# A change to a kernel

A Trainium2 kernel in Tile for eight cores. Each change is traced through the code before it is run; then its result is given, and at the end why.

## The inputs

From the reference program:

~~~python
kernel_name = 'mk_seq_postln_d2_jaxref_r8_2f73bf'
~~~

The reference program's inputs, by name, type and shape, before any split over the cores:

~~~text
L0_attn_x: bfloat16 [4, 1024, 128]
L0_attn_w_qkv: bfloat16 [128, 384]
L0_attn_b_qkv: bfloat16 [384]
L0_attn_w_proj: bfloat16 [128, 128]
L0_attn_b_proj: bfloat16 [128]
L0_ffn_Wr: bfloat16 [128, 8]
L0_ffn_br: bfloat16 [8]
L0_ffn_W1: bfloat16 [8, 128, 512]
L0_ffn_b1: bfloat16 [8, 512]
L0_ffn_W2: bfloat16 [8, 512, 128]
L0_ffn_b2: bfloat16 [8, 128]
L1_attn_Wq: bfloat16 [128, 128]
L1_attn_bq: bfloat16 [128]
L1_attn_Wk: bfloat16 [128, 128]
L1_attn_bk: bfloat16 [128]
L1_attn_Wv: bfloat16 [128, 128]
L1_attn_bv: bfloat16 [128]
L1_attn_Wo: bfloat16 [128, 128]
L1_attn_bo: bfloat16 [128]
L1_ffn_router_w: bfloat16 [32, 128]
L1_ffn_router_bias: bfloat16 [32]
L1_ffn_gate_w: bfloat16 [32, 128, 128]
L1_ffn_up_w: bfloat16 [32, 128, 128]
L1_ffn_down_w: bfloat16 [32, 128, 128]
L1_ffn_sgate_w: bfloat16 [512, 128]
L1_ffn_sup_w: bfloat16 [512, 128]
L1_ffn_sdown_w: bfloat16 [128, 512]
~~~

## The kernel

This version passes the check below. Parts that the changes do not touch are left out, as marked.

~~~python
import math
from itertools import chain
import ml_dtypes
import numpy as np
from concourse import bass, mybir
from concourse.kernels.custom_comms.mesh import (
    tile_mesh_allgather_device,
    tile_mesh_alltoall_device,
)
A = mybir.ActivationFunctionType
Op = mybir.AluOpType
BF = mybir.dt.bfloat16
F32 = mybir.dt.float32
X = mybir.AxisListType.X
GROUPS = [list(range(8))]
NT = 512
CAP = 615
BFN = ml_dtypes.bfloat16
BIG = float(np.float32(3.0e38).astype(BFN))
LIMIT = 70.0
def input_shard_spec():
    eight = ("core_a", "core_b", "hbm")
    return {
        "L0_attn_x": (("core_a", "core_b"), None, None),
        "L1_ffn_gate_w": (eight, None, None),
        "L1_ffn_up_w": (eight, None, None),
        "L1_ffn_down_w": (eight, None, None),
    }
def _split3(v):
    parts = []
    r = np.float64(v)
    for _ in range(3):
        p = np.float64(np.float32(r).astype(BFN))
        parts.append(p)
        r = r - p
    return parts
def _consts():
    p = np.arange(128)
# ... lines 39 to 68 left out
    pk[2] = n % 64
    pq = pk.copy()
    for i in range(7):
        pk[3 + i] = (n % 128) // 16 == i + 1
# ... lines 73 to 81 left out
    small[0, 128:] = np.tile(np.repeat([1.0, 0.0], 128), 2)
# ... lines 83 to 100 left out
    def pack(d, dt):
        offs, o, arrs = {}, 0, []
        for k, v in d.items():
            offs[k] = (o, v.shape[1])
            o += v.shape[1]
            arrs.append(v)
        return np.concatenate(arrs, 1).astype(dt), offs
    return pack(cb, BFN), pack(cf, np.float32), rows, cm, small, top
def kernel(tc, ins, outs):
    nc = tc.nc
# ... lines 111 to 118 left out
    PS = bass.MemoryType.PSUM
    with tc.tile_pool(name="w", bufs=1) as wp, tc.tile_pool(name="s", bufs=1) as sp:
        x_all = wp.tile([128, 2, 4, 128], BF, name="x_all")
        xin = ins["L0_attn_x"][:, :, :].rearrange("o (h i c r t) d -> (o c) i r h (t d)", h=2, i=4, c=2, r=32, t=2)
        cb = wp.tile([128, cb_np.shape[1]], BF, name="cb")
        nc.scalar.dma_start(out=cb[:], in_=cb_d[:, :])
        for c in range(2):
            for i in range(4):
                eng = nc.sync if i % 2 == 0 else nc.scalar
                eng.dma_start(
                    out=x_all[32 * i : 32 * i + 32, c].rearrange("p (h t) d -> p h (t d)", t=2), in_=xin[c, i]
                )
        wqkv = wp.tile([128, 384], BF, name="wqkv")
        nc.sync.dma_start(out=wqkv[:], in_=ins["L0_attn_w_qkv"][:, :])
        bb = wp.tile([2, 640], BF, name="bb")
        bqd = ins["L0_attn_b_qkv"][:].rearrange("(o n) -> o n", o=1)
        nc.gpsimd.dma_start(
            out=bb[0:1, 128:640].rearrange("p (v n) -> p v n", v=2),
            in_=bqd[:, 128:384].unsqueeze(1).to_broadcast([1, 2, 256]),
        )
        nc.gpsimd.dma_start(out=bb[1:2, :], in_=small_d[0:1, :])
        nc.gpsimd.dma_start(out=bb[0:1, 0:128], in_=bqd[:, 0:128])
        e8 = wp.tile([3, 128], BF, name="e8")
        nc.gpsimd.dma_start(out=e8[:], in_=small_d[1:4, 0:128])
        nc.scalar.preload_act_table_set("natural_log_exp_and_others")
        pid_v = nc.vector.partition_id()
        par_v = pid_v % 2
        bat_v = pid_v // 2
        wpr = wp.tile([128, 128], BF, name="wpr")
        nc.sync.dma_start(out=wpr[:], in_=ins["L0_attn_w_proj"][:, :])
        rowb = wp.tile([1, 1024], BF, name="rowb")
        def row(name, off, n):
            nc.gpsimd.dma_start(out=rowb[:, off : off + n], in_=ins[name][:].rearrange("(o n) -> o n", o=1))
            return rowb[0:1, off : off + n]
        bpr = row("L0_attn_b_proj", 0, 128)
        br = row("L0_ffn_br", 128, 8)
        wr = wp.tile([128, 8], BF, name="wr")
        nc.gpsimd.dma_start(out=wr[:], in_=ins["L0_ffn_Wr"][:, :])
        cf = wp.tile([128, cf_np.shape[1]], F32, name="cf")
        nc.sync.dma_start(out=cf[:], in_=cf_d[:, :])
        w12 = wp.tile([128, 2, 8, 512], BF, name="w12", tag="w12")
        w1 = w12[:, 0]
        w2 = w12[:, 1].rearrange("p e (c d) -> p e c d", c=4)
        b1 = wp.tile([128, 8, 4], BF, name="b1")
        nc.gpsimd.dma_start(out=b1[:], in_=ins["L0_ffn_b1"][:, :].rearrange("e (p c) -> p e c", c=4))
        b2 = wp.tile([128, 8, 128], BF, name="b2")
        nc.gpsimd.dma_start(
            out=b2[:], in_=ins["L0_ffn_b2"][:, :].rearrange("(o e) d -> o e d", o=1).to_broadcast([128, 8, 128])
        )
# ... lines 168 to 172 left out
        wat = wp.tile([128, 4, 128], BF, name="wat")
# ... lines 174 to 180 left out
        bqk = wp.tile([128, 2], BF, name="bqk")
        for i, nm in enumerate(("bq", "bk")):
            nc.gpsimd.dma_start(out=bqk[:, i : i + 1], in_=ins["L1_attn_" + nm][:].rearrange("(p o) -> p o", o=1))
        rows = wp.tile([128, rows_np.shape[1]], BF, name="rows")
        nc.gpsimd.memset(rows[:], 0.0)
        nc.gpsimd.dma_start(out=rows[0:10, :], in_=rows_d[:, :])
        cm = wp.tile([128, 128], BF, name="cm")
        nc.gpsimd.dma_start(out=cm[:], in_=cm_d[:, :])
        top = wp.tile([48, 512], BF, name="top")
        nc.gpsimd.dma_start(out=top[:], in_=top_d[:, :])
        rw1 = wp.tile([32, 128], BF, name="rw1")
        nc.gpsimd.dma_start(out=rw1[:], in_=ins["L1_ffn_router_w"][:, :])
        raw = wp.tile([128, 24, 128], BF, name="raw")
        for k, nm in enumerate(("gate", "up", "down")):
# ... lines 195 to 202 left out
        wt1 = wp.tile([128, 3, 4, 128], BF, name="wt1")
        wt = wp.tile([128, 8, 3, 4, 128], BF, name="wt")
        ws = wp.tile([128, 3, 4, 128], BF, name="ws")
        zz = wp.tile([128, 512], BF, name="zz")
        nc.vector.memset(zz[:], 0.0)
        ones = wp.tile([3, 512], BF, name="ones")
        nc.vector.memset(ones[:], 1.0)
        neg1 = wp.tile([128, 1], F32, name="neg1")
        nc.vector.memset(neg1[:], -1.0)
        epst = wp.tile([128, 1], F32, name="epst")
        nc.vector.memset(epst[:], 1e-5)
        onec = wp.tile([128, 1], BF, name="onec")
        nc.vector.memset(onec[:], 1.0)
        def cbs(k, rows=128):
            o, n = cbo[k]
            return cb[0:rows, o : o + n]
        def cfs(k, rows=128):
            o, n = cfo[k]
            return cf[0:rows, o : o + n]
        ident = cbs("ident")
        ones1 = ones[0:1, 0:128]
        def ln_nb(stt):
            mv, rs, nb = stt
            nc.vector.scalar_tensor_tensor(nb[:], mv[:, :, 0], -1.0, rs[:], Op.mult, Op.mult)
        def ln_stats(xs, tag, later=False):
            T = 2 * len(xs)
            st = sp.tile([128, T, 6], F32, name="st" + tag)
            mv = sp.tile([128, T, 2], F32, name="mv" + tag)
            rs = sp.tile([128, T], F32, name="rs" + tag)
            nb = sp.tile([128, T], F32, name="nb" + tag)
            for t in range(T):
                nc.vector.bn_stats(st[:, t, :], xs[t // 2][:, t % 2, :])
            for t in range(T):
                nc.vector.bn_aggr(mv[:, t, :], st[:, t, :])
            nc.scalar.activation(rs[:], mv[:, :, 1], A.Ln, bias=epst[:])
            nc.scalar.activation(rs[:], rs[:], A.Exp, scale=-0.5)
            if not later:
                ln_nb((mv, rs, nb))
            return mv, rs, nb
        def norm_v(dst, src, stt, t):
            mv, rs, nb = stt
            nc.vector.tensor_scalar(dst, src, mv[:, t, 0:1], rs[:, t : t + 1], Op.subtract, Op.mult)
        def norm_a(dst, src, stt, t):
            mv, rs, nb = stt
            nc.scalar.activation(dst, src, A.Identity, bias=nb[:, t : t + 1], scale=rs[:, t : t + 1])
        def layernorm(xs, tag):
            T = 2 * len(xs)
            stt = ln_stats(xs, tag)
            xf = sp.tile([128, T, 128], F32, name="xf" + tag)
            xh = sp.tile([128, T, 128], BF, name="xh" + tag)
            xl = sp.tile([128, T, 128], BF, name="xl" + tag)
            H = T // 2
            for i in range(H):
                for t in (2 * i, 2 * i + 1):
                    norm_a(xh[:, t, :], xs[i][:, t % 2, :], stt, t)
                h = H - 1 - i
                for t in (2 * h, 2 * h + 1):
                    norm_v(xf[:, t, :], xs[h][:, t % 2, :], stt, t)
            for h in reversed(range(T // 2)):
                ts = slice(2 * h, 2 * h + 2)
                nc.vector.tensor_tensor(xl[:, ts, :], xf[:, ts, :], xh[:, ts, :], Op.subtract)
            return xh, xl
        def flat(x):
            return x.rearrange("p t n -> p (t n)")
        s0 = tc.alloc_tile_pool(name="l0", bufs=1)
        pp_ = tc.alloc_tile_pool(name="psP", bufs=1, space=PS)
        pa = tc.alloc_tile_pool(name="psA", bufs=2, space=PS)
        pc = tc.alloc_tile_pool(name="psC", bufs=2, space=PS)
        nbt = [0]
        def bt(shape, dt, name):
            nbt[0] += 1
            return pp_.tile(shape, dt, name=name, tag=f"pv{nbt[0] % 2}")
# ... lines 275 to 278 left out
        def spin(pool, tag, n):
            pz = pool.tile([128, 512], F32, name="pz", tag=tag)
            for _ in range(n):
                nc.tensor.matmul(pz[:], lhsT=zz[:, 0:128], rhs=zz[:], start=True, stop=True)
        spin(pc, "pe", 8)
        xT = s0.tile([128, 2, 512], BF, name="xT")
        for c in range(2):
            pt = pa.tile([128, 512], BF, name="pt", tag="a")
            for t in range(4):
                nc.tensor.transpose(pt[:, 128 * t : 128 * t + 128], x_all[:, c, t, :], ident)
            if c == 0:
                nc.vector.tensor_copy(xT[:, c, :], pt[:])
            else:
                nc.scalar.copy(xT[:, c, :], pt[:])
        xoT = sp.tile([128, 512], BF, name="xoT")
        nc.vector.tensor_copy(xoT[:], xT[:, bass.ds(par_v, 1), :].rearrange("p o n -> p (o n)"))
        kf = s0.tile([128, 8, 128], BF, name="kf")
        va = s0.tile([128, 8, 128], BF, name="va")
        ek = s0.tile([128, 8, 128], BF, name="ek")
        for u in range(4):
            if u < 2:
                pk = bt([128, 2, 256], F32, "pk")
            else:
                pk = pc.tile([128, 2, 256], F32, name="pk", tag="ph")
# ... lines 303 to 314 left out
            if u % 2 == 0:
                nc.vector.tensor_copy(va[:, us, :], pk[:, :, 128:256])
            else:
                nc.scalar.copy(va[:, us, :], pk[:, :, 128:256])
        qf = s0.tile([128, 512], BF, name="qf")
        eq = s0.tile([128, 512], BF, name="eq")
        pq = pa.tile([128, 512], F32, name="pq", tag="a")
# ... lines 322 to 325 left out
        pkv = pa.tile([128, 132], F32, name="pkv", tag="a")
        for k in range(8):
            nc.tensor.matmul(pkv[:, 0:128], lhsT=va[:, k, :], rhs=kf[:, k, :], start=(k == 0), stop=(k == 7))
        for k in range(8):
            nc.tensor.matmul(pkv[:, 128:129], lhsT=kf[:, k, :], rhs=onec[:], start=(k == 0), stop=(k == 7))
        ksb = s0.tile([128, 128], BF, name="ksb")
        kvb = s0.tile([128, 128], BF, name="kvb")
        ksc = sp.tile([128, 1], F32, name="ksc")
        nc.vector.tensor_copy(ksc[:], pkv[:, 128:129])
        nc.vector.tensor_scalar(ksb[:], cbs("bd"), ksc[:], None, Op.mult)
        nc.vector.tensor_tensor(kvb[:], pkv[:, 0:128], cbs("bd"), Op.mult)
        py1 = [pc.tile([128, 2, 128], F32, name="py1", tag="pe") for _ in range(2)]
        for h in range(2):
            nc.tensor.matmul(
                flat(py1[h][:]), lhsT=ones1, rhs=bpr.unsqueeze(1).to_broadcast([1, 2, 128]), start=True, stop=False,
                skip_group_check=True,
            )
            for v in range(2):
                t = 2 * h + v
                nc.tensor.matmul(
                    py1[h][:, v, :], lhsT=xoT[:, 128 * t : 128 * t + 128], rhs=ident, start=False, stop=False,
                    skip_group_check=True,
                )
        pden = bt([128, 512], F32, "pden")
        nc.tensor.matmul(pden[:], lhsT=e8[:], rhs=ones[:], start=True, stop=False)
        nc.tensor.matmul(pden[:], lhsT=ksb[:], rhs=qf[:], start=False, stop=True)
        pkw = pa.tile([128, 128], F32, name="pkw", tag="a")
        nc.tensor.matmul(pkw[:], lhsT=kvb[:], rhs=wpr[:], start=True, stop=True)
        kvw = s0.tile([128, 128], BF, name="kvw")
        qn = s0.tile([128, 512], BF, name="qn")
        rden = s0.tile([128, 512], F32, name="rden")
        nc.vector.tensor_copy(kvw[:], pkw[:])
        for i in range(2):
            cs = slice(256 * i, 256 * i + 256)
            nc.scalar.activation(rden[:, cs], pden[:, cs], A.Ln)
            nc.scalar.activation(rden[:, cs], rden[:, cs], A.Exp, scale=-1.0)
            nc.vector.tensor_tensor(qn[:, cs], qf[:, cs], rden[:, cs], Op.mult)
            for t in (2 * i, 2 * i + 1):
                nc.tensor.matmul(
                    py1[i][:, t % 2, :], lhsT=qn[:, 128 * t : 128 * t + 128], rhs=kvw[:], start=False, stop=True,
                    skip_group_check=True,
                )
        wparts = [
            (wt1[:].rearrange("p a e n -> p (a e n)")[:, 0:1024], 0, 8),
            (wt1[:].rearrange("p a e n -> p (a e n)")[:, 1024:1536], 8, 4),
            (ws[:].rearrange("p a e n -> p (a e n)")[:, 0:1024], 12, 8),
            (ws[:].rearrange("p a e n -> p (a e n)")[:, 1024:1536], 20, 4),
        ]
        def wtrans(q):
            dst, base, n = wparts[q]
            pw = pc.tile([128, 1024], BF, name="pw", tag="ph" if q >= 2 else "pe")
            for i in range(n):
                nc.tensor.transpose(pw[:, 128 * i : 128 * i + 128], raw[:, base + i, :], ident)
            return lambda: (nc.vector.tensor_copy if q < 2 else nc.scalar.copy)(dst, pw[:, 0 : 128 * n])
        spin(pc, "ph", 8)
        x1h, x1l = layernorm(py1, "1")
        nc.scalar.preload_act_table_set("silu_and_others")
        def top_gates(pl, E, K, tag, T=4):
            bc = [128, T, E]
            m8 = sp.tile([128, T, 8], F32, name="m8" + tag)
            for t in range(T):
                nc.vector.max(m8[:, t, :], pl[:, t, :])
            ex = sp.tile(bc, F32, name="ex" + tag)
            mk = sp.tile(bc, F32, name="mk" + tag)
            nc.vector.tensor_tensor(ex[:], pl[:], m8[:, :, 0:1].to_broadcast(bc), Op.subtract)
            nc.scalar.activation(ex[:], ex[:], A.Tanh, scale=0.5)
            nc.vector.tensor_tensor(mk[:], pl[:], m8[:, :, K - 1 : K].to_broadcast(bc), Op.is_ge)
            den = sp.tile(bc, F32, name="den" + tag)
            nc.vector.tensor_scalar(den[:], ex[:], -1.0, 1.0, Op.mult, Op.add)
            nc.vector.reciprocal(den[:], den[:])
            nc.vector.scalar_tensor_tensor(ex[:], ex[:], 1.0, den[:], Op.add, Op.mult)
            sm = sp.tile([128, T], F32, name="sm" + tag)
            nc.vector.reduce_sum(sm[:], ex[:], axis=X)
            nc.vector.tensor_tensor(ex[:], ex[:], mk[:], Op.mult)
            nc.vector.reciprocal(sm[:], sm[:])
            nc.vector.tensor_tensor(ex[:], ex[:], sm[:].unsqueeze(2).to_broadcast(bc), Op.mult)
            return ex
        def logits(pl, xhT, xlT, w, bias, T=4):
            E = pl.shape[2]
            nc.tensor.matmul(
                flat(pl[:]), lhsT=ones1, rhs=bias.unsqueeze(1).to_broadcast([1, T, E]), start=True, stop=False,
                skip_group_check=True,
            )
            for xx in (xhT, xlT):
                for t in range(T):
                    nc.tensor.matmul(
                        pl[:, t, :], lhsT=xx[:, 128 * t : 128 * t + 128], rhs=w, start=False, stop=True,
                        skip_group_check=True,
                    )
        wqp = sp.tile([128, 4, 128], BF, name="wqp")
        wkp = sp.tile([128, 4, 128], BF, name="wkp")
        aq = sp.tile([128, 4, 128], BF, name="aq")
        ak = sp.tile([128, 4, 128], BF, name="ak")
        pqr = sp.tile([128, 512], BF, name="pqr")
        for wpad, wsrc, aug, asrc, bsrc in ((wqp, wat[:, 0, :], aq, 0, bq1), (wkp, wat[:, 1, :], ak, 512, bk1)):
            nc.gpsimd.memset(wpad[:], 0.0)
            nc.gpsimd.tensor_copy(
                wpad[:].rearrange("p g (j i) -> p (g j) i", i=32)[:, :, 0:8], wsrc.rearrange("p (g i) -> p g i", i=8)
            )
            nc.gpsimd.tensor_copy(aug[:].rearrange("p g n -> p (g n)"), rows[:, asrc : asrc + 512])
            nc.gpsimd.tensor_copy(
                aug[0:1].rearrange("p g (j i) -> p (g j) i", i=32)[:, :, 0:8], bsrc.rearrange("p (g i) -> p g i", i=8)
            )
# ... lines 429 to 433 left out
        msk = sp.tile([128, 64], BF, name="msk")
# ... lines 435 to 437 left out
        oe = sp.tile([128, 8, 4, 128], BF, name="oe", tag="oe")
        thr_all = sp.tile([128, 8], F32, name="thr_all")
        w1v = w1.rearrange("p e (h c) -> p e c h", c=4)
        hp = tc.alloc_tile_pool(name="hid", bufs=2)
        gT = s0.tile([8, 512], F32, name="gT")
        gv = s0.tile([8, 512], F32, name="gv")
        x1T = sp.tile([128, 512], BF, name="x1T")
        x1lT = sp.tile([128, 512], BF, name="x1lT")
        for xx, xxT in ((x1h, x1T), (x1l, x1lT)):
            pt = pa.tile([128, 512], BF, name="ptx", tag="a")
# ... lines 448 to 455 left out
        PASSES = 6
        lo = sp.tile([128, PASSES + 1], F32, name="lo")
        def search():
            pg = pa.tile([8, 512], F32, name="pg", tag="a")
# ... lines 460 to 466 left out
            vb = s0.tile([128, 512], F32, name="vb")
            nc.vector.tensor_copy(vb[:], pvb[:])
            thr = sp.tile([128, PASSES + 1], F32, name="thr")
            tb = sp.tile([128, PASSES + 1], F32, name="tb")
            cnt = sp.tile([128, PASSES], F32, name="cnt")
            nn = sp.tile([128, PASSES], F32, name="nn")
            junk = s0.tile([128, 512], F32, name="junk")
            junk2 = s0.tile([128, 16], F32, name="junk2")
# ... lines 475 to 477 left out
            for k in range(PASSES):
                wk = 16.0 ** -(k + 1)
                nc.vector.tensor_scalar(
                    junk[:], vb[:], thr[:, k : k + 1], None, Op.is_ge, Op.add, accum_out=cnt[:, k : k + 1]
                )
                yield
                pcn = pa.tile([128, 16], F32, name="pcn", tag="a")
                nc.tensor.matmul(
                    pcn[:], lhsT=cnt[:, k : k + 1].to_broadcast([128, 128]), rhs=cfs("hot"), start=True, stop=True
                )
                if k + 1 < PASSES:
                    nc.vector.tensor_tensor(tb[:, k : k + 1], lo[:, k : k + 1], cf[:, ro + k + 1 : ro + k + 2], Op.add)
                nc.vector.tensor_scalar(
                    junk2[:, 0:15], pcn[:, 1:16], CAP - 0.5, None, Op.is_ge, Op.add, accum_out=nn[:, k : k + 1]
                )
                if k + 1 < PASSES:
                    nc.vector.scalar_tensor_tensor(
                        thr[:, k + 1 : k + 2], nn[:, k : k + 1], wk, tb[:, k : k + 1], Op.mult, Op.add
                    )
                nc.vector.scalar_tensor_tensor(
                    lo[:, k + 1 : k + 2], nn[:, k : k + 1], wk, lo[:, k : k + 1], Op.mult, Op.add
                )
            tile_mesh_allgather_device(
                tc, thr_all[:].unsqueeze(2), lo[:, PASSES : PASSES + 1], "R p c -> S p R c", replica_groups=GROUPS
            )
        hes = {}
        def w2_part(e, t):
            pe, he = hes[e]
            for c in range(4):
                nc.tensor.matmul(
                    pe[:, t, :], lhsT=he[:, c, 128 * t : 128 * t + 128], rhs=w2[:, e, c, :],
                    start=(c == 0), stop=(c == 3),
                )
            if t == 3:
                nc.vector.tensor_tensor(
                    oe[:, e], pe[:], b2[:, e, :].unsqueeze(1).to_broadcast([128, 4, 128]), Op.add
                )
        srch = search()
        py = []
        kp = sp.tile([128, 4, 8], F32, name="kp")
        dgs = {}
        def keep():
            nc.vector.tensor_tensor(kp[:], gm[:], thr_all[:].unsqueeze(1).to_broadcast([128, 4, 8]), Op.is_ge)
            nc.vector.tensor_tensor(kp[:], kp[:], gm[:], Op.mult)
            for e in range(8):
                dgs[e] = hp.tile([128, 4, 128], BF, name=f"dg{e}", bufs=1)
            for e in range(8):
                nc.gpsimd.tensor_scalar(dgs[e][:, 3, :], ident, kp[:, 3, e : e + 1], None, Op.mult)
        def diag(e):
            for t in range(3 if e < 4 else 2):
                nc.vector.tensor_scalar(dgs[e][:, t, :], ident, kp[:, t, e : e + 1], None, Op.mult)
        def diag_a():
            for t, e in [(2, e) for e in range(4, 8)]:
                nc.scalar.activation(dgs[e][:, t, :], ident, A.Copy, scale=kp[:, t, e : e + 1])
        def py_start():
            for h in range(2):
                py.append(bt([128, 2, 128], F32, "py"))
                for i, xx in enumerate((x1h, x1l)):
                    nc.tensor.matmul(
                        flat(py[h][:]), lhsT=ident, rhs=flat(xx[:, 2 * h : 2 * h + 2, :]), start=(i == 0), stop=False,
                        skip_group_check=True,
                    )
        def combine(e):
            for t in range(4):
                nc.tensor.matmul(
                    py[t // 2][:, t % 2, :], lhsT=dgs[e][:, t, :], rhs=oe[:, e, t, :], start=False, stop=(e == 7),
                    skip_group_check=True,
                )
        at = (7, 19, 24, 29, 34, 39, 44, 49)
        for step in range(32):
            e, c = step // 4, step % 4
            if 2 * step in at:
                next(srch, None)
            if e < 8:
                if c == 0:
                    hes[e] = (pc.tile([128, 4, 128], F32, name="pe", tag="pe"), hp.tile([128, 4, 512], BF, name="he"))
                ph = pc.tile([128, 512], F32, name="ph", tag="ph")
                nc.tensor.matmul(ph[:], lhsT=w1v[:, e, c, :], rhs=x1T[:], start=True, stop=True)
                nc.scalar.activation(hes[e][1][:, c, :], ph[:], A.Silu, bias=b1[:, e, c : c + 1])
            if 2 * step + 1 in at:
                next(srch, None)
            if 0 < e < 8:
                w2_part(e - 1, c)
            if step == 28:
                keep()
            if step == 31:
                py_start()
                diag_a()
            if step >= 28:
                diag(step - 28)
        diag(4)
        diag(5)
        for t in range(3):
            w2_part(7, t)
        w2_part(7, 3)
        for d in range(8):
            if d >= 6:
                diag(d)
            combine(d)
        wev = [wtrans(q) for q in range(4)]
        spin(pa, "a", 4)
        nc.scalar.preload_act_table_set("natural_log_exp_and_others")
        stt2 = ln_stats(py, "2", later=True)
        wev[0]()
        ln_nb(stt2)
        xf2 = sp.tile([128, 4, 128], F32, name="xf2")
        x2h = sp.tile([128, 4, 128], BF, name="xh2")
        x2l = sp.tile([128, 4, 128], BF, name="xl2")
        for t in (2, 3):
            norm_v(x2h[:, t, :], py[1][:, t % 2, :], stt2, t)
        for t in (0, 1):
            norm_a(x2h[:, t, :], py[0][:, t % 2, :], stt2, t)
        x2T = sp.tile([128, 512], BF, name="x2T")
        x2v = x2T[:].rearrange("d (h p t) -> d h t p", h=2, t=2)
        for h, cp in ((1, nc.vector.tensor_copy), (0, nc.scalar.copy)):
            pt = pa.tile([128, 2, 128], BF, name="ptx2", tag="a")
            for t in range(2):
                nc.tensor.transpose(pt[:, t, :], x2h[:, 2 * h + t, :], ident)
            cp(x2v[:, h], pt[:])
        for fn in wev[1:4]:
            fn()
        for t in range(4):
            norm_v(xf2[:, t, :], py[t // 2][:, t % 2, :], stt2, t)
        xg = sp.tile([128, 8, 512], BF, name="xg", tag="xg")
        tile_mesh_allgather_device(tc, xg[:], x2T[:], "R p f -> S p R f", replica_groups=GROUPS)
        hp.release()
        pc.release()
        pa.release()
        s0.release()
        pq_ = tc.alloc_tile_pool(name="psQ", bufs=6, space=PS, reuse_waits="tile")
        prp = tc.alloc_tile_pool(name="pr", bufs=4)
        fp = tc.alloc_tile_pool(name="f1", bufs=3)
        QT = sp.tile([128, 4, 512], BF, name="QT")
        QD = sp.tile([128, 4, 512], BF, name="QD")
        KT = sp.tile([128, 4, 1024], BF, name="KT")
        VA = sp.tile([128, 8, 16, 9], BF, name="VA")
        def q_bank():
            return pq_.tile([128, 512], F32, name="pj", tag="pj")
        mx2 = sp.tile([16, 2], F32, name="mx2")
        mxg = sp.tile([16, 8, 2], F32, name="mxg")
        sq = prp.tile([128, 3, 512], BF, name="P")
        for i in range(2):
            pn = q_bank()
            nc.tensor.matmul(pn[:], lhsT=wat[:, i, :], rhs=x2T[:], start=True, stop=True)
            nc.scalar.activation(sq[:, i, :], pn[:], A.Square, bias=bqk[:, i : i + 1])
        def q_proj(g):
            pj = q_bank()
            nc.tensor.matmul(pj[:], lhsT=aq[:, g, :], rhs=pqr[:], start=True, stop=False)
            nc.tensor.matmul(pj[:], lhsT=wqp[:, g, :], rhs=x2T[:], start=False, stop=True)
            nc.scalar.copy(QD[:, g, :], pj[:])
            return lambda: nc.vector.tensor_scalar(QT[:, g, :], QD[:, g, :], cfs("rowm"), None, Op.mult)
        later = []
        for i in range(2):
            later.append(q_proj(i))
            ph2 = bt([16, 512], F32, "ph2")
            nc.tensor.matmul(ph2[:], lhsT=cbs("hd"), rhs=sq[:, i, :], start=True, stop=True)
            nc.vector.reduce_max(mx2[:, i : i + 1], ph2[:], axis=X)
        tile_mesh_allgather_device(tc, mxg[:], mx2[:], "R p c -> S p R c", replica_groups=GROUPS)
        tile_mesh_allgather_device(
            tc, wt[:].rearrange("p r a e n -> p r (a e n)"), wt1[:].rearrange("p a e n -> p (a e n)"),
            "R p f -> S p R f", replica_groups=GROUPS,
        )
        nc.gpsimd.memset(VA[:], 1.0)
        for h in range(2):
            ts = slice(2 * h, 2 * h + 2)
            nc.vector.tensor_tensor(x2l[:, ts, :], xf2[:, ts, :], x2h[:, ts, :], Op.subtract)
        for i in range(2, 4):
            later.append(q_proj(i))
        for fn in later[0:2]:
            fn()
        rwT = sp.tile([128, 32], BF, name="rwT")
        prw = bt([128, 32], BF, "prw")
        nc.tensor.transpose(prw[:], rw1[:], cb[0:32, 0:32])
        nc.vector.tensor_copy(rwT[:], prw[:])
        kts = [(g, 0) for g in range(4)] + [("v", 0)] + [(g, 1) for g in range(4)] + [("v", 1)]
        def k_pre(k, pj):
            g, c = kts[k]
            if g == "v":
                lh, rh = ones1, bv1.unsqueeze(1).to_broadcast([1, 4, 128])
            else:
                lh, rh = ak[:, g, :], pkt[:, 512 * c : 512 * c + 512]
            nc.tensor.matmul(pj[:], lhsT=lh, rhs=rh, start=True, stop=False, skip_group_check=True)
        def k_main(k, pj):
            g, c = kts[k]
            if g == "v":
                for v in range(4):
                    kb = 4 * c + v
                    nc.tensor.matmul(
                        pj[:, 128 * v : 128 * v + 128], lhsT=xk[:, 128 * kb : 128 * kb + 128], rhs=wat[:, 2, :],
                        start=False, stop=True, skip_group_check=True,
                    )
                (nc.scalar.copy if c else nc.vector.tensor_copy)(
                    VA[:, 4 * c : 4 * c + 4, :, 0:8], pj[:].rearrange("p (k h e) -> p k h e", h=16, e=8)
                )
                return
            cs = slice(512 * c, 512 * c + 512)
            nc.tensor.matmul(pj[:], lhsT=wkp[:, g, :], rhs=xk[:, cs], start=False, stop=True, skip_group_check=True)
            if k in (0, 2, 5, 7):
                nc.scalar.copy(KT[:, g, cs], pj[:])
            else:
                nc.vector.tensor_copy(KT[:, g, cs], pj[:])
        pjs = [q_bank() for _ in range(6)]
        for k in range(6):
            k_pre(k, pjs[k])
        xk = sp.tile([128, 1024], BF, name="xk")
        xgv = xg[:].rearrange("p (b c) f -> p b c f", c=2)
        for c in range(2):
            nc.vector.tensor_copy(
                xk[:].rearrange("p (i c r) -> p c i r", c=2, r=64)[:, c],
                xgv[:, bass.ds(bat_v, 1), c, :].rearrange("p o (i r) -> p (o i) r", r=64),
            )
        for fn in later[2:4]:
            fn()
        for k in range(6):
            k_main(k, pjs[k])
            if k == 4:
                mxa = sp.tile([16, 2], F32, name="mxa")
                safe = sp.tile([16, 1], BF, name="safe")
                nc.vector.reduce_max(mxa[:], mxg[:].rearrange("p r c -> p c r"), axis=X)
                nc.vector.tensor_tensor(mxa[:, 0:1], mxa[:, 0:1], mxa[:, 1:2], Op.mult)
                nc.vector.tensor_scalar(safe[:], mxa[:, 0:1], 8.0 * LIMIT * LIMIT, None, Op.is_lt)
        flag = sp.tile([1, 1], mybir.dt.int32, name="flag")
        pjs = [bt([128, 512], F32, "pj2") for _ in range(2)] + [q_bank() for _ in range(2)]
        for k in range(6, 10):
            pj = pjs[k - 6]
            k_pre(k, pj)
            k_main(k, pj)
            if k == 7:
                pfl = pq_.tile([1, 1], F32, name="pfl", tag="pj")
                nc.tensor.matmul(pfl[:], lhsT=safe[:], rhs=onec[0:16, :], start=True, stop=True)
                nc.vector.tensor_scalar(flag[:], pfl[:], -1.0, 16.0, Op.mult, Op.add)
        unsafe = nc.values_load(
            flag[0:1, 0:1], engines=(mybir.EngineType.PE, mybir.EngineType.DVE), min_val=0, max_val=16
        )
        pq_.release()
        px = tc.alloc_tile_pool(name="psX", bufs=2, space=PS, reuse_waits="tile")
        def s_tile():
            return px.tile([128, 3, 512], F32, name="S", tag="S")
        def shift_by_max():
            f2 = prp.tile([128, 3, 256], F32, name="fb2", tag="P")
            f3 = prp.tile([128, 3, 512], BF, name="fb3", tag="P")
            m2 = f3[:, 0, 0:128]
            mq = f3[:, 0, 128:384]
            nc.vector.tensor_copy(
                m2.rearrange("p (a n) -> p a n", a=2), msk[:].unsqueeze(1).to_broadcast([128, 2, 64])
            )
            pm = bt([128, 128], BF, "pm")
            nc.tensor.transpose(pm[:], m2, ident)
            half = BIG / 2
            nc.vector.memset(mq[64:128, 0:128], 0.0)
            nc.vector.memset(mq[0:64, 128:256], -half)
            for i in range(2):
                r = slice(64 * i, 64 * i + 64)
                nc.vector.tensor_scalar(mq[r, 128 * i : 128 * i + 128], pm[r, :], 0.5, half, Op.mult, Op.subtract)
            mx = f2[:, 0, 0:64].rearrange("p (t h) -> p t h", t=4)
            heads = [(g, j) for j in range(4) for g in range(4)]
            for t in range(4):
                nk = 256 * (t + 1)
                per = 1536 // nk
                for h0 in range(0, 16, per):
                    hs = heads[h0 : h0 + per]
                    S = s_tile()
                    sv = S[:].rearrange("p b n -> p (b n)")
                    for i, (g, j) in enumerate(hs):
                        r = slice(32 * j, 32 * j + 32)
                        a = nk * i
                        while a < nk * i + nk:
                            b = min(nk * i + nk, (a // 512 + 1) * 512)
                            nc.tensor.matmul(
                                sv[:, a:b], lhsT=QT[r, g, 128 * t : 128 * t + 128],
                                rhs=KT[r, g, a - nk * i : b - nk * i], start=True, stop=False,
# ... lines 749 to 780 left out
        for hf in range(2):
            b0 = 4 * hf
            q0 = 256 * hf
            dst = gd if hf else fb
            for g in range(4):
                for j in range(4):
                    dst.append([
                        (g, j, b0, 0, q0, 256), (g, j, b0 + 3, 256, q0 + 192, 64), (g, j, b0 + 1, 320, q0 + 64, 192),
                    ])
            for j in range(4):
                dst.insert(0 if hf else 8, [(g, j, b0 + 2, 128 * g, q0 + 128, 128) for g in range(4)])
        for kb in range(0, 4, 2):
            for g in range(4):
# ... lines 794 to 796 left out
        def take(lst, used):
            cand = [b for b in lst if b[0][1] not in used] or lst
            left = [sum(c[0][1] == j for c in lst) for j in range(4)]
            b = max(cand, key=lambda b: left[b[0][1]])
            lst.remove(b)
            used.add(b[0][1])
            banks.append(b)
        for k in range(24):
            used = set()
            if k < 8:
                pick = (fb, fb, go) if k % 2 else (fb, fb, fb)
            else:
                pick = (gd, gd, go) if k in (8, 9, 15, 17) else (gd, go, go)
            for lst in pick:
                take(lst, used)
        assert not (fb or go or gd)
        last0 = 7
        NCH = len(banks) // 3
        pv = [pp_.tile([128, 2, 16, 9], F32, name=f"pv{i}", tag=f"pv{i}") for i in range(2)]
        started = [False, False]
        Ps = {}
        def diag_offs(segs):
            offs = [s[3] for s in segs if s[4] == 64 * s[2]]
            if offs == [0, 128, 256, 384]:
                return [(0, 4, 128)]
            if offs == [0, 256, 320]:
                return [(0, 1, 64), (256, 2, 64)]
            assert offs == []
            return []
        def qk(k):
            S = s_tile()
            P = prp.tile([128, 3, 512], BF, name="P")
            bk = banks[3 * k : 3 * k + 3]
            n = max(len(s) for s in bk)
            for i in range(n):
                for b, segs in enumerate(bk):
# ... lines 833 to 838 left out
                    if q0 == 64 * kb:
                        parts = [(QD, 0, 64)] + ([(QT, 64, N - 64)] if N > 64 else [])
                    for qsrc, o, w in parts:
                        nc.tensor.matmul(
# ... lines 843 to 847 left out
        def mask(k):
            P = Ps[k]
# ... lines 850 to 862 left out
        def pvm(k):
            P = Ps.pop(k)
# ... lines 865 to 878 left out
        wgd = [nc.dram_tensor(f"wg_scratch{i}", [32, 256], BF) for i in range(2)]
        wbc = [wp.tile([128, 32, 256], BF, name=f"wbc{i}", tag=("w12", "big")[i]) for i in range(2)]
        res = {}
        def rsqrt(stt):
            mv, rs, nb = stt
            v = sp.tile([128, 2], F32, name="nwv")
            a = sp.tile([128, 2], F32, name="nwa")
            i0 = sp.tile([128, 2], mybir.dt.int32, name="nwi")
# ... lines 887 to 898 left out
        def bn(src, stt, st):
            mv = stt[0]
            for t in range(2):
                nc.vector.bn_stats(st[:, t, :], src[:, t, :])
            for t in range(2):
                nc.vector.bn_aggr(mv[:, t, :], st[:, t, :])
        def post(hf):
# ... lines 906 to 909 left out
            F = {}
            def tl(name, shape, dt=F32):
                F[name] = sp.tile(shape, dt, name=name + s)
                return F[name]
            rc1 = tl("rc1", [128, 2, 16])
            o1 = tl("o1", [128, 2, 128], BF)
# ... lines 916 to 929 left out
            def pt_(shape, dt, name):
                return pp_.tile(shape, dt, name=name + s, tag=tag)
            def o_norm():
                nc.vector.reciprocal(rc1[:], pv[hf][:, :, :, 8])
                nc.vector.tensor_tensor(
                    o1[:].rearrange("p t (h e) -> p t h e", e=8), pv[hf][:, :, :, 0:8],
                    rc1[:].unsqueeze(3).to_broadcast([128, 2, 16, 8]), Op.mult,
                )
            def o_tr():
                pt = pt_([128, 256], BF, "pto")
                for t in range(2):
                    nc.tensor.transpose(pt[:, 128 * t : 128 * t + 128], o1[:, t, :], ident)
                F["pto"] = pt
            def o_ev():
                nc.vector.tensor_copy(o1T[:].rearrange("p a b -> p (a b)"), F["pto"][:])
            def pre():
                if hf == 0:
                    F["pp"] = pt_([128, 2, 128], F32, "pp")[:]
                else:
                    F["pp"] = yp[0][:, 2:4, :]
                pp = F["pp"]
# ... lines 951 to 959 left out
            def proj():
                pp = F["pp"]
                for t in range(2):
                    nc.tensor.matmul(
                        pp[:, t, :], lhsT=o1T[:, :, t], rhs=wat[:, 3, :], start=False, stop=True, skip_group_check=True
                    )
            def bn_():
                bn(F["pp"], stt, st)
            def rstd():
                nc.scalar.activation(stt[1][:], stt[0][:, :, 1], A.Ln, bias=epst[:])
                nc.scalar.activation(stt[1][:], stt[1][:], A.Exp, scale=-0.5)
            F["nw"] = rsqrt(stt)
            def nw():
                next(F["nw"], None)
            def nb():
                ln_nb(stt)
            def xf_(t):
                norm_v(xf[:, t, :], F["pp"][:, t, :], stt, t)
            def xh_():
                for t in range(2):
                    norm_a(xh[:, t, :], F["pp"][:, t, :], stt, t)
            def xhv():
                nc.vector.tensor_copy(xh[:], xf[:])
            def xl_():
                nc.vector.tensor_tensor(xl[:], xf[:], xh[:], Op.subtract)
            def x_tr():
                pt = F["ptx"] = pt_([128, 2, 256], BF, "ptx")
                for i, xx in enumerate((xh, xl)):
                    for t in range(2):
                        nc.tensor.transpose(pt[:, i, 128 * t : 128 * t + 128], xx[:, t, :], ident)
            def x_ev():
                nc.vector.tensor_copy(x3T[:], F["ptx"][:])
                res[hf] = (xh, xl, x3T)
            def lg():
                F["pl"] = pt_([128, 2, 32], F32, "pl3")
                logits(F["pl"], x3T[:, 0, :], x3T[:, 1, :], rwT[:], rb1, T=2)
            def mx():
                pl = F["pl"]
                for t in range(2):
                    nc.vector.max(m8[:, t, :], pl[:, t, :])
                nc.vector.tensor_tensor(ex[:], pl[:], m8[:, :, 0:1].to_broadcast(bc), Op.subtract)
                nc.vector.tensor_tensor(mk[:], pl[:], m8[:, :, 3:4].to_broadcast(bc), Op.is_ge)
            def expo():
                if hf == 0:
                    nc.scalar.activation(ex[:], ex[:], A.Exp)
                else:
                    nc.scalar.activation(ex[:], ex[:], A.Tanh, scale=0.5)
            def gate0():
                if hf == 1:
                    den = tl("den", bc)
                    nc.vector.tensor_scalar(den[:], ex[:], -1.0, 1.0, Op.mult, Op.add)
                    nc.vector.reciprocal(den[:], den[:])
                    nc.vector.scalar_tensor_tensor(ex[:], ex[:], 1.0, den[:], Op.add, Op.mult)
            def gate1():
                nc.vector.reduce_sum(sm[:], ex[:], axis=X)
                nc.vector.tensor_tensor(ex[:], ex[:], mk[:], Op.mult)
                nc.vector.reduce_sum(s4[:], ex[:], axis=X)
            def gate2():
                nc.vector.scalar_tensor_tensor(s4[:], sm[:], 1e-12, s4[:], Op.mult, Op.max)
                nc.vector.reciprocal(s4[:], s4[:])
                nc.vector.tensor_tensor(wg[:], ex[:], s4[:].unsqueeze(2).to_broadcast(bc), Op.mult)
            def g_tr():
                pg3 = pt_([32, 256], BF, "pg3")
                for t in range(2):
                    nc.tensor.transpose(pg3[:, 128 * t : 128 * t + 128], wg[:, t, :], ident)
                F["pg3"] = pg3
            def g_ev():
                nc.vector.tensor_copy(wgT[:], F["pg3"][:])
                nc.sync.dma_start(out=wgd[hf][:, :], in_=wgT[:])
                for q in range(4):
                    nc.sync.dma_start(
                        out=wbc[hf][:, 8 * q : 8 * q + 8, :],
                        in_=wgd[hf][8 * q : 8 * q + 8, :].rearrange("(o e) n -> o e n", o=1).to_broadcast([128, 8, 256]),
                    )
            return dict(
                o_norm=o_norm, o_tr=o_tr, proj=proj, rstd=rstd, nb=nb, xf0=lambda: xf_(0), xf1=lambda: xf_(1), xh=xh_,
                xl=xl_, x_tr=x_tr, x_ev=x_ev, lg=lg, mx=mx, ex=expo, g0=gate0, g1=gate1, g2=gate2, g_tr=g_tr,
                o_ev=o_ev, pre=pre, pre1=lambda: next(F.setdefault("pg", pre()), None), bn=bn_, nw=nw, xhv=xhv, g_ev=g_ev,
            )
        def finish(hf):
            s = str(hf)
            y4 = sp.tile([128, 2, 128], BF, name="y4" + s)
            if hf == 0:
                st = sp.tile([128, 2, 6], F32, name="st40")
                stt = tuple(sp.tile(sh, F32, name=nm) for sh, nm in (([128, 2, 2], "mv40"), ([128, 2], "rs40"), ([128, 2], "nb40")))
# ... lines 1045 to 1048 left out
                for t in range(2):
                    norm_v(y4[:, t, :], py4[hf][:, t, :], stt, t)
            else:
                stt = ln_stats([py4[hf]], "4" + s)
                norm_v(y4[:, 0, :], py4[hf][:, 0, :], stt, 0)
                norm_a(y4[:, 1, :], py4[hf][:, 1, :], stt, 1)
            yg = sp.tile([128, 8, 2, 128], BF, name="yg" + s, tag=("oe", "xg")[hf])
# ... lines 1056 to 1060 left out
            for k in range(8):
                i, c = k // 2, k % 2
                eng = nc.sync if hf == 0 or k % 2 == 0 else nc.scalar
                eng.dma_start(out=od[hf, i, c], in_=ygv[32 * i : 32 * i + 32, c])
        gu = {}
        xws = {}
        def gating(hf, n_, force=None):
            if n_ < 2 or (hf, n_) in xws:
                return
            xT_ = res[hf][2][:, 0, :]
            i0 = 2 * (n_ - 2)
            xw = fp.tile([128, 2, 256], BF, name="xw", bufs=16)
            eng = force or nc.vector
            eng.tensor_tensor(
                xw[:], wbc[hf][:, i0 : i0 + 2, :], xT_.unsqueeze(1).to_broadcast([128, 2, 256]), Op.mult
            )
            xws[hf, n_] = xw
        def gate_up(hf, n_, spins=0):
            xT_ = res[hf][2][:, 0, :]
            if n_ < 2:
                wsl, xw = [ws[:, :, 2 * n_ + i] for i in range(2)], None
            else:
                i0 = 2 * (n_ - 2)
                wsl = [wt[:, (i0 + i) // 4, :, (i0 + i) % 4] for i in range(2)]
                gating(hf, n_)
                xw = xws.pop((hf, n_))
            pgt = pg_.tile([128, 512], F32, name="pgt")
            put = pg_.tile([128, 512], F32, name="put")
# ... lines 1089 to 1092 left out
            for i in range(2):
                nc.tensor.matmul(
                    put[:, 256 * i : 256 * i + 256], lhsT=wsl[i][:, 1],
                    rhs=xT_ if n_ < 2 else xw[:, i, :], start=True, stop=True,
                )
            gu[hf, n_] = (pgt, put, wsl)
        def act_pair(hf, n_):
            pgt, put, wsl = gu[hf, n_]
            sg = fp.tile([128, 512], BF, name="sg")
            nc.scalar.activation(sg[:], pgt[:], A.Silu)
            hh = fp.tile([128, 2, 256], BF, name="hh", bufs=4)
            if (n_ % 2 if hf == 0 else n_ % 3 == 2):
                us = fp.tile([128, 512], BF, name="us")
                nc.scalar.copy(us[:], put[:])
                nc.vector.tensor_tensor(flat(hh[:]), us[:], sg[:], Op.mult)
            else:
                nc.vector.tensor_tensor(flat(hh[:]), put[:], sg[:], Op.mult)
            gu[hf, n_] = (hh, wsl)
        def down(hf, n_):
            hh, wsl = gu.pop((hf, n_))
            for i in range(2):
                for t in range(2):
                    nc.tensor.matmul(
                        py4[hf][:, t, :], lhsT=hh[:, i, 128 * t : 128 * t + 128], rhs=wsl[i][:, 2],
                        start=False, stop=True, skip_group_check=True,
                    )
        py4 = {}
        yp = {}
        def resid(hf):
            x3h, x3l, x3T = res[hf]
            yp[hf] = pp_.tile([128, 4, 128], F32, name=f"py4{hf}", tag=f"pv{hf}")
            py4[hf] = yp[hf][:, 0:2, :]
            for i, xx in enumerate((x3h, x3l)):
                nc.tensor.matmul(
                    flat(py4[hf]), lhsT=ident, rhs=flat(xx[:]), start=(i == 0), stop=False, skip_group_check=True
                )
                yield
# ... lines 1130 to 1134 left out
        def run(steps, names):
            for nm in names.split():
                steps[nm]()
        qk(0)
        qk(1)
        for k in range(NCH):
# ... lines 1141 to 1143 left out
            if k == NCH - 2:
                px.release()
                pg_ = tc.alloc_tile_pool(name="psG", bufs=3, space=PS, reuse_waits="tile")
# ... lines 1147 to 1155 left out
            if k == NCH - 3:
                for n_ in range(2, 18):
                    gating(0, n_, nc.gpsimd)
        seq = [(hf, n_) for hf in range(2) for n_ in range(18)]
        nc.scalar.preload_act_table_set("silu_and_others")
# ... lines 1161 to 1168 left out
        def more():
            for n_ in range(2, 18):
                if n_ % 4:
                    gating(1, n_, nc.gpsimd)
        steps1["more"] = more
        steps1["rest"] = lambda: list(early)
        def step(i):
            run(steps1, plan1.get((k, i), ""))
# ... lines 1177 to 1204 left out
~~~

## The check

Each version is built for the chip and then run in the instruction-level simulator with its race detector on. The run must end, and the outputs must be finite and agree with the reference within bounds. A version can fail by a data race, a semaphore race, a deadlock, NaN or inf, wrong values, a read of memory that it has not written, or a refusal by the build. The simulator fills memory that was never written with NaN and refuses most reads of bytes that still belong to an earlier tile. Tile gives a tile its slot at its first write; tiles of one tag take their slots in the order in which the code first writes them, while other ready work may be reordered; a deadlock over slots is found when the kernel is built. The race detector takes semaphore waits and drains, with what follows from them, as order. Queue order serves between TensorE's matmuls and transposes, except in the row-tile case below; on another engine it does not order a compute instruction's write after an earlier compute instruction's read, whatever the distance. It also counts as data races, when nothing orders them, two engines on one PSUM bank and 32-partition quadrant, reads included; two matmuls from different row tiles of one tiling mode into one bank and quadrant; and two Pool instructions in which different Q7 cores both read or both write the same 16 partitions, the cores being counted from each operand's start partition. A wait on an engine's compute instruction covers its earlier compute instructions. Most reads of SBUF or PSUM bytes last written under another tensor's name are refused, padding included.

## Change 1, to the kernel above

~~~diff
--- before.py
+++ after.py
@@ -376,7 +376,7 @@
             pw = pc.tile([128, 1024], BF, name="pw", tag="ph" if q >= 2 else "pe")
             for i in range(n):
                 nc.tensor.transpose(pw[:, 128 * i : 128 * i + 128], raw[:, base + i, :], ident)
-            return lambda: (nc.vector.tensor_copy if q < 2 else nc.scalar.copy)(dst, pw[:, 0 : 128 * n])
+            return lambda: (nc.vector.tensor_copy, nc.vector.tensor_copy, nc.gpsimd.tensor_copy, nc.scalar.copy)[q](dst, pw[:, 0 : 128 * n])
         spin(pc, "ph", 8)
         x1h, x1l = layernorm(py1, "1")
         nc.scalar.preload_act_table_set("silu_and_others")
@@ -521,13 +521,13 @@
             nc.vector.tensor_tensor(kp[:], kp[:], gm[:], Op.mult)
             for e in range(8):
                 dgs[e] = hp.tile([128, 4, 128], BF, name=f"dg{e}", bufs=1)
-            for e in range(8):
+            for e in range(6):
                 nc.gpsimd.tensor_scalar(dgs[e][:, 3, :], ident, kp[:, 3, e : e + 1], None, Op.mult)
         def diag(e):
-            for t in range(3 if e < 4 else 2):
+            for t in range(3 if e < 4 else 2 if e < 6 else 1):
                 nc.vector.tensor_scalar(dgs[e][:, t, :], ident, kp[:, t, e : e + 1], None, Op.mult)
         def diag_a():
-            for t, e in [(2, e) for e in range(4, 8)]:
+            for t, e in [(2, e) for e in range(4, 8)] + [(t, e) for e in (6, 7) for t in (1, 3)]:
                 nc.scalar.activation(dgs[e][:, t, :], ident, A.Copy, scale=kp[:, t, e : e + 1])
         def py_start():
             for h in range(2):
@@ -574,11 +574,12 @@
             if d >= 6:
                 diag(d)
             combine(d)
-        wev = [wtrans(q) for q in range(4)]
+        wev = {q: wtrans(q) for q in (0, 2, 1, 3)}
         spin(pa, "a", 4)
         nc.scalar.preload_act_table_set("natural_log_exp_and_others")
         stt2 = ln_stats(py, "2", later=True)
         wev[0]()
+        wev[2]()
         ln_nb(stt2)
         xf2 = sp.tile([128, 4, 128], F32, name="xf2")
         x2h = sp.tile([128, 4, 128], BF, name="xh2")
@@ -594,8 +595,8 @@
             for t in range(2):
                 nc.tensor.transpose(pt[:, t, :], x2h[:, 2 * h + t, :], ident)
             cp(x2v[:, h], pt[:])
-        for fn in wev[1:4]:
-            fn()
+        wev[1]()
+        wev[3]()
         for t in range(4):
             norm_v(xf2[:, t, :], py[t // 2][:, t % 2, :], stt2, t)
         xg = sp.tile([128, 8, 512], BF, name="xg", tag="xg")
@@ -666,13 +667,13 @@
                         pj[:, 128 * v : 128 * v + 128], lhsT=xk[:, 128 * kb : 128 * kb + 128], rhs=wat[:, 2, :],
                         start=False, stop=True, skip_group_check=True,
                     )
-                (nc.scalar.copy if c else nc.vector.tensor_copy)(
+                nc.vector.tensor_copy(
                     VA[:, 4 * c : 4 * c + 4, :, 0:8], pj[:].rearrange("p (k h e) -> p k h e", h=16, e=8)
                 )
                 return
             cs = slice(512 * c, 512 * c + 512)
             nc.tensor.matmul(pj[:], lhsT=wkp[:, g, :], rhs=xk[:, cs], start=False, stop=True, skip_group_check=True)
-            if k in (0, 2, 5, 7):
+            if k in (0, 2, 5, 7, 8):
                 nc.scalar.copy(KT[:, g, cs], pj[:])
             else:
                 nc.vector.tensor_copy(KT[:, g, cs], pj[:])
@@ -690,7 +691,7 @@
             fn()
         for k in range(6):
             k_main(k, pjs[k])
-            if k == 4:
+            if k == 3:
                 mxa = sp.tile([16, 2], F32, name="mxa")
                 safe = sp.tile([16, 1], BF, name="safe")
                 nc.vector.reduce_max(mxa[:], mxg[:].rearrange("p r c -> p c r"), axis=X)
@@ -702,7 +703,7 @@
             pj = pjs[k - 6]
             k_pre(k, pj)
             k_main(k, pj)
-            if k == 7:
+            if k == 8:
                 pfl = pq_.tile([1, 1], F32, name="pfl", tag="pj")
                 nc.tensor.matmul(pfl[:], lhsT=safe[:], rhs=onec[0:16, :], start=True, stop=True)
                 nc.vector.tensor_scalar(flag[:], pfl[:], -1.0, 16.0, Op.mult, Op.add)
~~~

### Trace

1. The hunks in order.
 - `wtrans`: the returned evacuation is picked from a 4-tuple by `q`; it reads `pw` (PSUM pool `pc`, tags "pe"/"ph") and writes slices of `wt1` or `ws`.
 - `keep`, `diag`, `diag_a`: the split of the `dgs[e]` slices over Pool, VectorE and ScalarE.
 - `wev`: a dict built in the order 0, 2, 1, 3, touching the slots of "pe" and "ph".
 - `wev[2]()` moves to just after `wev[0]()`.
 - `wev[1]()` and `wev[3]()` replace the loop over `wev[1:4]`.
 - `k_main`: the "v" evacuation is always on VectorE, and k = 8 goes to ScalarE.
 - The `mxa`/`safe` block moves from k == 4 to k == 3.
 - The `pfl`/`flag` block moves from k == 7 to k == 8, tag "pj".

2. The evacuation tuple. The line is `(nc.vector.tensor_copy, nc.vector.tensor_copy, nc.gpsimd.tensor_copy, nc.scalar.copy)[q](dst, pw[:, 0 : 128 * n])`. For q = 0 and q = 1 it gives VectorE, as before. For q = 3 it gives ScalarE, as before. For q = 2 the old expression gave `nc.scalar.copy`; index 2 now gives `nc.gpsimd.tensor_copy`. The closure's `q` is the parameter of `wtrans`, so each lambda holds its own value and no late binding shifts the index.
 Operands for q = 2: `wparts[2]` is `(ws...[:, 0:1024], 12, 8)`, so dst is 1024 bf16 columns of `ws`, an SBUF tile from `wp`. The source is `pw[:, 0:1024]`.

3. Is `pw` in PSUM? `pw = pc.tile([128, 1024], BF, name="pw", ...)` and `pc = tc.alloc_tile_pool(name="psC", bufs=2, space=PS)`, with `PS = bass.MemoryType.PSUM`. It is also the output of `nc.tensor.transpose`, and TensorE writes only PSUM. So the Pool instruction has a PSUM source. The Trainium skill's page "PSUM — Partial Sum Buffer" says GpSimd has no PSUM read or write port and that a GpSimd operation with a PSUM operand fails the back end's verifier. The engine is named explicitly as `nc.gpsimd`, not `nc.any`, so no routing moves it to another engine.
 Is the lambda called? `wev = {q: wtrans(q) for q in (0, 2, 1, 3)}` stores it under key 2, and `wev[2]()` runs unconditionally at trace time. The instruction is therefore emitted for every core. This is a refusal at build, independent of schedule.

4. The `dgs` split. Who writes each of the 32 slices before `combine(e)` reads `dgs[e][:, t, :]`?
 - e = 0..3: `diag` writes t = 0, 1, 2; Pool writes t = 3, since `range(6)` includes them.
 - e = 4, 5: `diag` writes t = 0, 1; `diag_a` writes t = 2; Pool writes t = 3.
 - e = 6, 7: `diag` writes only t = 0 (`else 1`); `diag_a` writes t = 2 from the first list and t = 1, 3 from `[(t, e) for e in (6, 7) for t in (1, 3)]`.
 All 32 are written exactly once. `diag_a` unpacks `for t, e in`, and both lists hold pairs in that order. It runs at step 31, after `keep()` at step 28 created the tiles and wrote `kp`; `combine(6)` and `combine(7)` come later. The ScalarE operands are `ident` and a [128, 1] fp32 scale, both in SBUF. Coverage is complete.

5. The order of `wev`. Can building 0, 2, 1, 3 make a cycle over slots? Each tag has two slots. On "pe", q = 0 is first written, then q = 1; on "ph", q = 2, then q = 3. Within each tag the order is the same as under 0, 1, 2, 3. The earlier users of "pe" (the `pe` tiles of experts 6 and 7) are read by the `oe` additions, both traced before `wtrans`. Earlier `ph` tiles are read by the Silu activations. No transpose of `wtrans` waits on a read traced later: two tiles per tag fit two slots. The calls 0, 2, then 1, 3 cover every key. No cycle arises here.
 The `ws` half written by q = 2 is read later by `gate_up` (partly left out) through `wsl`, and the write is traced long before it. The `wt1` halves are complete before the allgather of `wt1`, since q = 0 and q = 1 are both called before it.

6. `k_main`. With `kts`, k = 4 is ("v", 0), k = 5..8 are (0, 1)..(3, 1), and k = 9 is ("v", 1). The "v" copies write `VA[:, 0:4]` and `VA[:, 4:8]` from PSUM on VectorE, legal and disjoint. k = 8 writes `KT[:, 3, 512:1024]` by ScalarE, also a PSUM read into SBUF bf16. Each `KT` slice still has one writer: k = 0, 2, 5, 7, 8 on ScalarE and 1, 3, 6 on VectorE. The `memset` of `VA` to 1.0 on Pool precedes by dependency. That hunk holds.

7. `safe` at k == 3. It reads `mxg`, filled by the allgather traced before `later[2:4]`, and `mxa` is written whole before use. `safe` is written before `pfl` reads it at k == 8. The move brings the work one trip earlier on VectorE, and its inputs do not depend on k = 4.

8. `pfl` at k == 8. Slots of tag "pj" number six. `pjs = [bt(...), bt(...)] + [q_bank(), q_bank()]`, so k = 6 and 7 use the `pv` tags and k = 8, 9 use "pj". The first writes are now k = 8's bank, `pfl`, k = 9's bank; before, `pfl` came first of the three. The six preceding banks, k = 0..5, all have readers traced earlier, so three of those slots can be freed without waiting on anything behind them. Is `flag` still ready? Its write stays before `nc.values_load(flag[0:1, 0:1], ...)`, since k == 8 is inside `range(6, 10)`. `pq_.release()` follows that load. No read of an unwritten byte and no cycle appears.

9. Weighing. Steps 4 to 8 close. The only fault is in step 2 and step 3: the Pool `tensor_copy` for q = 2 takes a PSUM tile as input. It does not depend on schedule or data and is met at build, before any simulated run could show a value or a race. The forecast is that the build refuses the kernel.

Verdict before the run: the build refuses it (chance of passing: 2 in 100).

### Result

The version was refused by the build.

~~~text
ValueError: I-878 (InstTensorCopy): ins[0], tensor 'pw_838', is in PSUM, which the Pool engine (nc.gpsimd) cannot read or write, and the compiler refuses it. Issue this instruction on nc.vector or nc.scalar, or give it a tensor in SBUF
~~~

## Trying a fix

Steps 2 and 3 of the trace found this fault: the tuple in `wtrans` gives `nc.gpsimd.tensor_copy` for q = 2. The refused InstTensorCopy, I-878, has `pw_838` as ins[0], a `pw` tile of the PSUM pool `pc`, which Pool cannot read. ScalarE, as before the change, can.

~~~diff
--- before.py
+++ after.py
@@ -377,5 +377,5 @@
             for i in range(n):
                 nc.tensor.transpose(pw[:, 128 * i : 128 * i + 128], raw[:, base + i, :], ident)
-            return lambda: (nc.vector.tensor_copy, nc.vector.tensor_copy, nc.gpsimd.tensor_copy, nc.scalar.copy)[q](dst, pw[:, 0 : 128 * n])
+            return lambda: (nc.vector.tensor_copy, nc.vector.tensor_copy, nc.scalar.copy, nc.scalar.copy)[q](dst, pw[:, 0 : 128 * n])
         spin(pc, "ph", 8)
         x1h, x1l = layernorm(py1, "1")
~~~

With q = 2 on ScalarE no changed Pool instruction touches PSUM: the `dgs` products read `ident` and `kp` in SBUF. The slices, tag order and writers stay as steps 4 to 8 count them. The remaining risk is a fault that the refusal hid, in the slot order of "pj" around `pfl` at k == 8 or in the early `wev[2]()`, where left-out lines could matter. Both look ordered, so a pass is likely. Chance of passing: 87 in 100.

The patched version passed the check.

The run confirms that the Pool read of PSUM was the only fault the check finds in this version; the patched version was not run on a chip. The patch cures the fault: ScalarE does the copy for q = 2. It gives up one part of the change, the move of that copy off ScalarE, and keeps the other hunks, which passed together and were not tested singly. No other printed place needs mending.

## Why change 1 failed

The rule that decides the case is that Pool has no port to PSUM. The message states it, and so does the Trainium skill's page "PSUM — Partial Sum Buffer". An engine named outright, instead of through `nc.any`, is not rerouted. Before the change the same closure sent q = 0 and q = 1 to VectorE and q = 2 and q = 3 to `nc.scalar.copy`, two engines that read PSUM.

On a chip. The build refuses this version, so no program exists and nothing reaches a chip.

The trace in hindsight. Steps 2 and 3 decided the case, and they hold. The refusal itself settled nothing about steps 4 to 8. The patched version keeps every other hunk as the change wrote it: the `dgs` split, the order 0, 2, 1, 3 of `wev` with the early `wev[2]()`, and the edits to `k_main`, `safe` and `pfl`. Its pass bears out the conclusions of steps 4 to 8 as a whole, with the copy for q = 2 on ScalarE, though not each reason given in them. The mention of the partly left-out `gate_up` in step 5 carried no weight in the verdict.

To carry over. When a change moves a copy to another engine through an indexed choice, evaluate every index and check the memory space of each operand: a copy out of a PSUM tile may go to VectorE or ScalarE but not to `nc.gpsimd`.
